# Setup stores of the key rows, keys and values moved from the sync queue to the GpSimd queue, with one semaphore per value store

A Trainium2 kernel in raw Bass, reviewed for correctness before it was run.

## The reference

~~~python
import numpy as np
import jax
import jax.numpy as jnp
def _softmax(x, axis=-1):
    return jax.nn.softmax(x, axis=axis)
def _gelu(x):
    return jax.nn.gelu(x, approximate=True)
def _silu(x):
    return jax.nn.silu(x)
def _sigmoid(x):
    return jax.nn.sigmoid(x)
def _layernorm(x, axis=-1, eps=1e-05):
    m = jnp.mean(x, axis=axis, keepdims=True)
    v = jnp.var(x, axis=axis, keepdims=True)
    return (x - m) / jnp.sqrt(v + eps)
def _scatter_add(tgt, idx, src, axis=0):
    return tgt.at[idx].add(src)
def _segment_sum(src, seg, n):
    return jax.ops.segment_sum(src, seg, n)
kernel_name = 'mk_xattn_ffn_d1_seqx_r2_1772a6'
def setup_inputs(seed: int=0):
    np.random.seed(seed)
    _w = jnp.asarray
    def _rec_inputs():
        import jax
        import jax.numpy as jnp
        _rk = jax.random.key(seed)
        x = -0.0002928 + 1 * jax.random.normal(jax.random.fold_in(_rk, 1), (4, 2048, 512), jnp.float32)
        _lenS = 2048 - jax.random.randint(jax.random.fold_in(_rk, 7), (4,), 0, max(1, 2048 // 4) + 1, jnp.int32)
        _lenS2 = 154 - jax.random.randint(jax.random.fold_in(_rk, 8), (4,), 0, max(1, 154 // 4) + 1, jnp.int32)
        _ctx_1024P = jax.random.normal(jax.random.fold_in(_rk, 11), (4, 16, 512), jnp.float32)
        _ctx_1024c = jax.random.dirichlet(jax.random.fold_in(_rk, 511), 0.3 * jnp.ones((16,), jnp.float32), (4, 154))
        _ctx_1024t = jnp.einsum('bsk,bkd->bsd', _ctx_1024c, _ctx_1024P)
        _ctx_1024t = _ctx_1024t * jax.lax.rsqrt(jnp.mean(jnp.square(_ctx_1024t)) + 1e-12) * 0.953939
        ctx_1024 = -1.39393e-06 + 0.999914 * (_ctx_1024t + 0.3 * jax.random.normal(jax.random.fold_in(_rk, 611), (4, 154, 512), jnp.float32))
        return (x, ctx_1024)
    x, ctx_1024 = _rec_inputs()
    def _L0_xattn_setup():
        import jax, jax.numpy as jnp
        import numpy as np
        import math
        B, T, D = (2, 1024, 512)
        H = 16
        KV = 8
        NREP = H // KV
        DH = D // H
        DEPTH = 12
        LAMBDA_INIT = 0.8 - 0.6 * math.exp(-0.3 * DEPTH)
        EPS = 1e-05
        key = jax.random.key(seed)
        ks = jax.random.split(key, 9)
        s = 0.02
        return {'q': jax.random.normal(ks[0], (B, T, D), jnp.float32), 'k': jax.random.normal(ks[1], (B, T, D), jnp.float32), 'v': jax.random.normal(ks[2], (B, T, D), jnp.float32), 'Wq': jax.random.normal(ks[3], (2 * H * DH, D), jnp.float32) * s, 'Wk': jax.random.normal(ks[4], (2 * KV * DH, D), jnp.float32) * s, 'Wv': jax.random.normal(ks[5], (KV * DH, D), jnp.float32) * s, 'Wo': jax.random.normal(ks[6], (D, D), jnp.float32) * s, 'lam': jnp.asarray(LAMBDA_INIT, jnp.float32), 'g': jnp.ones((D,), jnp.float32)}
    _L0_xattn_all = _L0_xattn_setup()
    _L0_xattn_in = {k: v for k, v in _L0_xattn_all.items() if k in ('Wq', 'Wk', 'Wv', 'Wo', 'lam', 'g')}
    del _L0_xattn_all
    def _L0_ffn_setup():
        import jax, jax.numpy as jnp
        import numpy as np
        LN_EPS = 1e-05
        def layer_norm(x, g, b):
            mu = jnp.mean(x, axis=-1, keepdims=True)
            var = jnp.mean(jnp.square(x - mu), axis=-1, keepdims=True)
            return (x - mu) * jax.lax.rsqrt(var + LN_EPS) * g + b
        def ternary_quant(w):
            scale = 1.0 / jnp.clip(jnp.mean(jnp.abs(w)), 1e-05)
            wq = jnp.clip(jnp.round(w * scale), -1.0, 1.0) / scale
            return w + jax.lax.stop_gradient(wq - w)
        key = jax.random.key(seed)
        ks = jax.random.split(key, 3)
        dim, hidden = (512, 2048)
        B, S = (8, 512)
        x = jax.random.normal(ks[0], (B, S, dim), dtype=jnp.float32)
        w1 = jax.random.normal(ks[1], (hidden, dim), dtype=jnp.float32) * 0.02
        w2 = jax.random.normal(ks[2], (dim, hidden), dtype=jnp.float32) * 0.02
        return {'x': x, 'ln1_g': jnp.ones((dim,), jnp.float32), 'ln1_b': jnp.zeros((dim,), jnp.float32), 'w1': w1, 'b1': jnp.zeros((hidden,), jnp.float32), 'ln2_g': jnp.ones((hidden,), jnp.float32), 'ln2_b': jnp.zeros((hidden,), jnp.float32), 'w2': w2, 'b2': jnp.zeros((dim,), jnp.float32)}
    _L0_ffn_all = _L0_ffn_setup()
    _L0_ffn_in = {k: v for k, v in _L0_ffn_all.items() if k in ('ln1_g', 'ln1_b', 'w1', 'b1', 'ln2_g', 'ln2_b', 'w2', 'b2')}
    del _L0_ffn_all
    return {'x': x, 'ctx_1024': ctx_1024, 'L0_xattn_Wq': _L0_xattn_in['Wq'], 'L0_xattn_Wk': _L0_xattn_in['Wk'], 'L0_xattn_Wv': _L0_xattn_in['Wv'], 'L0_xattn_Wo': _L0_xattn_in['Wo'], 'L0_xattn_lam': _L0_xattn_in['lam'], 'L0_xattn_g': _L0_xattn_in['g'], 'L0_ffn_ln1_g': _L0_ffn_in['ln1_g'], 'L0_ffn_ln1_b': _L0_ffn_in['ln1_b'], 'L0_ffn_w1': _L0_ffn_in['w1'], 'L0_ffn_b1': _L0_ffn_in['b1'], 'L0_ffn_ln2_g': _L0_ffn_in['ln2_g'], 'L0_ffn_ln2_b': _L0_ffn_in['ln2_b'], 'L0_ffn_w2': _L0_ffn_in['w2'], 'L0_ffn_b2': _L0_ffn_in['b2']}
def reference(x, ctx_1024, L0_xattn_Wq, L0_xattn_Wk, L0_xattn_Wv, L0_xattn_Wo, L0_xattn_lam, L0_xattn_g, L0_ffn_ln1_g, L0_ffn_ln1_b, L0_ffn_w1, L0_ffn_b1, L0_ffn_ln2_g, L0_ffn_ln2_b, L0_ffn_w2, L0_ffn_b2):
    import jax
    import jax.numpy as jnp
    def _L0_xattn_ref(q, k, v, Wq, Wk, Wv, Wo, lam, g):
        import jax, jax.numpy as jnp
        import numpy as np
        import math
        B, T, D = (2, 1024, 512)
        H = 16
        KV = 8
        NREP = H // KV
        DH = D // H
        DEPTH = 12
        LAMBDA_INIT = 0.8 - 0.6 * math.exp(-0.3 * DEPTH)
        EPS = 1e-05
        bsz, tgt_len, _ = q.shape
        src_len = k.shape[1]
        qp = q @ Wq.T
        kp = k @ Wk.T
        vp = v @ Wv.T
        q1, q2 = jnp.split(qp, 2, axis=-1)
        k1, k2 = jnp.split(kp, 2, axis=-1)
        q1 = q1.reshape(bsz, tgt_len, H, DH).transpose(0, 2, 1, 3)
        q2 = q2.reshape(bsz, tgt_len, H, DH).transpose(0, 2, 1, 3)
        k1 = k1.reshape(bsz, src_len, KV, DH).transpose(0, 2, 1, 3)
        k2 = k2.reshape(bsz, src_len, KV, DH).transpose(0, 2, 1, 3)
        vh = vp.reshape(bsz, src_len, KV, DH).transpose(0, 2, 1, 3)
        k1 = jnp.repeat(k1, NREP, axis=1)
        k2 = jnp.repeat(k2, NREP, axis=1)
        vh = jnp.repeat(vh, NREP, axis=1)
        scaling = 1.0
        s1 = jnp.einsum('bhtd,bhsd->bhts', q1, k1) * scaling
        s2 = jnp.einsum('bhtd,bhsd->bhts', q2, k2) * scaling
        w1 = jax.nn.softmax(s1.astype(jnp.float32), axis=-1).astype(q.dtype)
        w2 = jax.nn.softmax(s2.astype(jnp.float32), axis=-1).astype(q.dtype)
        w = w1 - lam * w2
        attn = jnp.einsum('bhts,bhsd->bhtd', w, vh)
        attn = attn.transpose(0, 2, 1, 3).reshape(bsz, tgt_len, D)
        rms = jax.lax.rsqrt(jnp.mean(attn * attn, axis=-1, keepdims=True) + EPS)
        attn = attn * rms * g
        attn = attn * (1.0 - LAMBDA_INIT)
        return attn @ Wo.T
    def _L0_ffn_ref(x, ln1_g, ln1_b, w1, b1, ln2_g, ln2_b, w2, b2):
        import jax, jax.numpy as jnp
        import numpy as np
        LN_EPS = 1e-05
        def layer_norm(x, g, b):
            mu = jnp.mean(x, axis=-1, keepdims=True)
            var = jnp.mean(jnp.square(x - mu), axis=-1, keepdims=True)
            return (x - mu) * jax.lax.rsqrt(var + LN_EPS) * g + b
        def ternary_quant(w):
            scale = 1.0 / jnp.clip(jnp.mean(jnp.abs(w)), 1e-05)
            wq = jnp.clip(jnp.round(w * scale), -1.0, 1.0) / scale
            return w + jax.lax.stop_gradient(wq - w)
        h = layer_norm(x, ln1_g, ln1_b)
        h = jnp.einsum('bsd,hd->bsh', h, ternary_quant(w1)) + b1
        h = jax.nn.gelu(h, approximate=False)
        h = layer_norm(h, ln2_g, ln2_b)
        out = jnp.einsum('bsh,dh->bsd', h, ternary_quant(w2)) + b2
        return out
    x = x + _L0_xattn_ref(_layernorm(x, axis=-1), ctx_1024, ctx_1024, L0_xattn_Wq, L0_xattn_Wk, L0_xattn_Wv, L0_xattn_Wo, L0_xattn_lam, L0_xattn_g)
    x = x + _L0_ffn_ref(_layernorm(x, axis=-1), L0_ffn_ln1_g, L0_ffn_ln1_b, L0_ffn_w1, L0_ffn_b1, L0_ffn_ln2_g, L0_ffn_ln2_b, L0_ffn_w2, L0_ffn_b2)
    return x
_drawn_inputs = setup_inputs
def setup_inputs(seed=0):
    import zlib
    import numpy as np
    out = dict(_drawn_inputs(seed))
    spreads = {'L0_xattn_g': (1.0, 0.6),
     'L0_ffn_ln1_g': (1.0, 0.2),
     'L0_ffn_ln1_b': (0.0, 0.1),
     'L0_ffn_b1': (0.0, 0.1),
     'L0_ffn_ln2_g': (1.0, 0.2),
     'L0_ffn_ln2_b': (0.0, 0.1),
     'L0_ffn_b2': (0.0, 0.1)}
    factors = {}
    for name, (base, spread) in spreads.items():
        noise = np.random.default_rng([zlib.crc32(name.encode()), seed]).standard_normal(out[name].shape)
        drawn = base * np.exp(spread * noise) if base else spread * noise
        out[name] = jnp.asarray(drawn.astype(out[name].dtype))
    for name, factor in factors.items():
        out[name] = (out[name] * factor).astype(out[name].dtype)
    return out
~~~

## The kernel before

This version passed the check below.

Parts that the change does not touch are left out, as marked.

~~~python
import math
from contextlib import ExitStack
import concourse.bass as bass
from concourse import mybir
F32 = mybir.dt.float32
F16 = mybir.dt.float16
ALU = mybir.AluOpType
ACT = mybir.ActivationFunctionType
AX = mybir.AxisListType
P = 128
D = 512
KD = D // P
BATCH, T, S = 4, 2048, 154
H, KV, DH = 16, 8, 32
HID = 2048
JH = HID // P
TB = 512
TT = TB // P
NBLK = BATCH * T // TB
BLK_PER_BATCH = T // TB
UNITS = 2 * H
KUNITS = 2 * KV
QM = UNITS * DH // P
UPT = P // DH
SR = S - P
SPAD = P + DH
STK = 3 * DH
STKM = STK + 2
MSCALE = 64.0
WSCALE = 256.0
ASCALE = 16.0
PSCALE = 1024.0
VSCALE = 16.0
OSCALE = PSCALE * VSCALE
EPS = 1e-5
LAMBDA_INIT = 0.8 - 0.6 * math.exp(-0.3 * 12)
UPB = 3
TBLK = -(-UNITS // UPB)
NT = TT * TBLK
ORDER = [m for p in range(QM // 2) for m in (p, p + QM // 2)]
ATTEND = [(w[0], int(w[1:] or 0)) for w in (
    "e2 g f2 y0 y1 s0 q0 z0 z1 y2 s1 v0 s2 h3 v1 s3 i3 v2 y3 s4 a0 v3 s5 q1 z2 v4 s6 a1 q2 v5 z3 s7 q3 v6 a2 v7 a3").split()]
QATT, QEARLY = 4, 7
FLAG = 3
NG = 3
LN1_ROWS_AT = {2: (0,), 3: (1,), 4: (2,), 5: (3,)}
X_HI_AT = {6: (0,), 7: (1,), 8: (2,), 9: (3,)}
X_LO_AT = {7: (0,), 8: (1,), 9: (2,), 10: (3,)}
def tokens(text):
    return [(w[0], int(w[1:])) for w in text.split()]
PE_PROLOGUE = tokens("x0 q0 q1 a0 q2 t0 t1 t2 q3 t3 t4 t5 q4 t6 t7 m0 q5 t8 t9 m1 q6 t10 m2 t11 q7 m3 t12 m4 t13 m5 t14 "
                     "m6 t15 m7 m8 m9 m10 n0")
DVE_PROLOGUE = tokens("x0 a0 t0 t1 t2 t3 t4 t5 t6 t7 t8 m0 t9 t10 t11 m1 t12 t13 m2 t14 t15 m3 m4 m5 m6 m7 m8 m9 m10 n0 n1")
ACT_PROLOGUE = tokens("x0 q0 q1 a0 q2 t0 t1 t2 q3 t3 t4 t5 q4 t6 t7 q5 t8 t9 q6 t10 t11 q7 t12 t13 t14 t15")
POOL_PROLOGUE = tokens("q0 q1 q2 q3 q4 q5 q6 q7")
FIRST = tokens("r1 w0 s0 b0 w1 s1 x1 w2 v0 w3 q0 s2 w4 v1 w5 s3 w6 v2 q1 w7 s4 a0 v3 w8 w9 s5 q2 v4 w10 s6 a1 v5 q3 w11 s7 v6 w12 "
               "a2 v7 w13 a3 w14 w15")
ROUNDED_AHEAD, SIGNS_AHEAD = 3, 2
ROUNDER = 1.5 * 2.0 ** 23
W1_ORDER = (6,) + tuple(n for n in range(16) if n != 6)
W1_CUTS, W2_PIECES = (0, 4, 8, 10, 14, 16), 4
W_PIECES = len(W1_CUTS) - 1 + W2_PIECES
LOADS_AT = {14: (0,), 15: (1,), 16: (2, 3), 17: (4, 5), 18: (6,), 19: (7,), 20: (8,)}
SUMS_BY_ACT, SUMS_BY_DVE = {17: 0, 19: 2, 20: 4, 22: 5, JH * 2: 7}, {18: 1, 20: 3, JH * 2: 6, JH * 2 + 1: 8}
VECTORS_AT = (1, 2, 3, 5, 6)
MAXIMA_AT = (1, 2, 2) + (3,) * (JH - 3)
TLAST = JH - 1
PAIR = 2 * UPT
QDMA = 3 * UPT * 16
def key_unit(slot):
    u = UPT * ORDER[slot // UPT] + slot % UPT
    return u // H * KV + (u % H) // (H // KV)
def maxima_beside(j):
# ... lines 74 to 84 left out
def build(nc, x, ctx, wq, wk, wv, wo, lam, g, ln1_g, ln1_b, w1, b1, ln2_g, ln2_b, w2, b2, out):
    x_blk = x.rearrange("b t d -> (b t) d").rearrange("(c s p) d -> c p s d", s=TT, p=P)
    out_blk = out.rearrange("b t d -> (b t) d").rearrange("(c s p) d -> c p s d", s=TT, p=P)
    k_store = nc.dram_tensor("k_store", (STKM, KUNITS, BATCH, SPAD), F16, kind="Internal").ap()
    v_store = nc.dram_tensor("v_store", (BATCH, P, KV * DH + QM // 2 * P), F32, kind="Internal").ap()
    VM = KV * DH
    with ExitStack() as es:
        def sb(name, shape, dt):
            return es.enter_context(nc.sbuf_tensor(name, shape, dt))
        def sem(name):
            return es.enter_context(nc.semaphore(name))
        ps = es.enter_context(nc.psum_tensor("ps", [P, 8, 512], F32))
        B_SREST, B_Q, B_O, B_L = 4, 5, 6, 7
# ... lines 98 to 109 left out
        B_H = 4
        wqT_hi, wqT_lo = sb("wqT_hi", [P, KD, 2 * H * DH], F16), sb("wqT_lo", [P, KD, 2 * H * DH], F16)
        woT_hi, woT_lo = sb("woT_hi", [P, KD, D], F16), sb("woT_lo", [P, KD, D], F16)
        w1T, w2T = sb("w1T", [P, KD, HID], F16), sb("w2T", [P, JH, D], F16)
# ... lines 114 to 119 left out
        NV = sum(n for _, n in vec_src)
# ... lines 121 to 128 left out
        g2_row, out_const = sb("g2_row", [P, D], F32), sb("out_const", [P, D], F32)
        k_att = sb("k_att", [P, KUNITS, SPAD], F16)
        v_att = sb("v_att", [P, VM + QM // 2 * P], F32)
        stack_raw = sb("stack_raw", [P, UNITS * TB // 2], F32)
        stack = stack_raw[:].bitcast(F16).rearrange("p (u t) -> p u t", u=UNITS)
        ctxT = stack_raw[:, 0:KD * BATCH * S].rearrange("p (k b s) -> p k b s", k=KD, b=BATCH)
        o1 = KD * BATCH * S
        wkT = stack_raw[:, o1:o1 + KD * D].rearrange("p (k n) -> p k n", k=KD)
        wvT = stack_raw[:, o1 + KD * D:o1 + KD * (D + VM)].rearrange("p (k n) -> p k n", k=KD)
        o2 = o1 + KD * (D + VM)
        NSTG = 5
        stage = stack_raw[:, o2:o2 + NSTG * D].rearrange("p (n d) -> p n d", n=NSTG)
        ARENA = 2 * 5 * TB + 3 * TT * D + JH * TB - TT * D
        arena = sb("arena", [P, ARENA], F32)
# ... lines 143 to 181 left out
        sign_first = g2_row[:].bitcast(F16).rearrange("p (n t) -> p n t", n=2)
        k16 = attn_raw[:, 0:KV * BATCH * SPAD // 2].bitcast(F16).rearrange(
            "p (m e b s) -> p m e b s", m=KUNITS // UPT, e=2, b=BATCH)
        vec_rows = sq_acc[0:NV, 0:P]
        v_new = [attn_raw[:, at:at + 3 * TB // 2] for at in (6 * TB, 15 * TB // 2, 0, 3 * TB // 2)]
        v_first, v_second = attn_raw[:, 6 * TB:], attn_raw[:, 0:3 * TB]
        bias_sums = attn_raw[:, 8 * TB:8 * TB + 4 * JH].rearrange("p (e j) -> p e j", e=2)
        krows = k_att[0:2]
        ln2_16 = sb("ln2_16", [P, 2, 2, JH], F16)
        stats = sb("stats", [P, 2, TT, 6], F32)
        gate = sb("gate", [P, 1], F32)
        table = sb("table", [P, 2], F32)
        mv = sb("mv", [P, 2, TT, 2], F32)
        var = sb("var", [P, 4, TT], F32)
        rstd = sb("rstd", [P, 4, TT], F32)
        rms_scale = sb("rms_scale", [P, TT], F32)
        offset1 = sb("offset1", [P, TT], F32)
        mean_g, meansq_g, var_g = sb("mean_g", [P, TT], F32), sb("meansq_g", [P, TT], F32), sb("var_g", [P, TT], F32)
        scale_g, shift_g = sb("scale_g", [P, TT], F32), sb("shift_g", [P, TT], F32)
        s_ident0, s_ident, s_consts = sem("ident_zero"), sem("ident_ready"), sem("consts_ready")
        s_vec, s_vect, s_vecc = sem("vectors_loaded"), sem("vectors_transposed"), sem("vectors_copied")
        s_w = [sem(f"ffn_weights_loaded{n}") for n in range(W_PIECES)]
        s_stage = [sem(f"stage_loaded{n}") for n in range(NSTG)]
        s_tile, s_tile_hi, s_tile_out = sem("tile_transposed"), sem("tile_hi"), sem("tile_out")
        s_gcol = sem("g_scaled")
        s_kv, s_k_hi, s_k_lo = sem("kv_product"), sem("k_hi"), sem("k_lo")
        s_kst, s_vst = sem("k_stored"), [sem("v_stored0"), sem("v_stored1")]
        s_krst, s_vnew = sem("key_rows_stored"), sem("v_new")
        s_krows, s_v0 = sem("key_rows"), sem("v_cleared")
        s_aabs = sem("abs_summed_by_scalar")
        s_abs, s_abssum, s_scale = sem("abs_summed"), sem("abs_total"), sem("scale_step")
        s_round, s_sign, s_ternT, s_ternC = (sem(n) for n in (
            "weights_rounded", "sign_ready", "ternary_transposed", "ternary_copied"))
        s_w2 = sem("w2_transposed")
        s_b1ln, s_l2, s_pick, s_lnrow, s_lncopy, s_spread, s_bias, s_rows = (sem(n) for n in (
            "b1ln_split", "ln2_split", "pick_ready", "ln2_product", "ln2_copied", "ln2_spread", "bias_ready", "rows_ready"))
        s_xin, s_xres, s_katt, s_vatt = (sem(n) for n in (
            "x_in_loaded", "x_res_loaded", "k_att_loaded", "v_att_loaded"))
        s_st1, s_ag1, s_var1, s_rstd1, s_xhat1 = (sem(n) for n in (
            "ln1_stats", "ln1_aggr", "ln1_var", "ln1_rstd", "ln1_rows"))
        s_off1 = sem("ln1_offsets")
        s_xt, s_xt_hi, s_xt_lo = sem("x_transposed"), sem("x_hi"), sem("x_lo")
        s_xr_hi, s_xr32, s_xr_lo, s_xd = sem("x_rows_hi"), sem("x_rows_f32"), sem("x_rows_lo"), sem("x_rows_transposed")
        s_q, s_q_hi, s_q_lo = sem("q_product"), sem("q_hi"), sem("q_lo")
        s_pair_seen = sem("q_pair_seen")
        s_qst = [sem("even_pair_stacked"), sem("odd_pair_stacked")]
        s_t, s_tmax, s_nmhi, s_nmlo, s_nmt, s_nmc, s_nmst = (sem(n) for n in (
            "row_scores", "row_max", "negmax_hi", "negmax_lo", "negmax_transposed", "negmax_copied", "negmax_stacked"))
# ... lines 230 to 242 left out
        s_gstep, s_gscaled = sem("gelu_ln_small_step"), sem("gelu_ln_scaled")
        tiles = [(ctx[b, r:r + n, :], n, "ctx", (b, r)) for b in range(BATCH) for r, n in ((0, P), (P, SR))]
        tiles += [(wk[r * P:(r + 1) * P, :], P, "wk", r) for r in range(D // P)]
        tiles += [(wv[r * P:(r + 1) * P, :], P, "wv", r) for r in range(VM // P)]
        tiles += [(wo[r * P:(r + 1) * P, :], P, "wo", r) for r in range(KD)]
        tiles += [(wq[r * P:(r + 1) * P, :], P, "wq", r) for r in range(QM)]
        N_KV_TILES = 2 * BATCH + D // P + VM // P
        KGRP = [(m, pair) for m in range(KUNITS * DH // P) for pair in range(BATCH // 2)]
        NTERN = 2 * JH
        NVEC = len(vec_src) + 2
        T_KEYS, T_VALUES = 2 * BATCH + D // P, N_KV_TILES + 2
        TERN_BANK = (0, 1, 2, 4)
        def x_bank(c, tt):
            return (B_Q, B_O, B_L, B_Q)[tt] if c else tt
        VEC_AT = N_KV_TILES - 3
        def keys_beside(n):
            return [g for g in range(len(KGRP)) if T_KEYS + g // 2 == n]
        def values_beside(n):
            return [b for b in range(BATCH) if T_VALUES + b == n]
        def ternary_bank(n):
            return TERN_BANK[n % 4]
# ... lines 264 to 275 left out
        def weight_piece(g):
            n1 = len(W1_CUTS) - 1
            if g < n1:
                r0, r1 = W1_CUTS[g], W1_CUTS[g + 1]
                dst = w1_region(r0, r1)
                return dst, dst.rearrange("p (r d) -> p r d", d=D), w1.rearrange("(r p) d -> p r d", p=P)[:, r0:r1, :], (0, g)
            r = g - n1
            dst = gg_raw[:, r * HID:(r + 1) * HID]
            return dst, dst, w2.rearrange("(r p) h -> r p h", p=P)[r], (1, r)
        def natural(n):
            if n < JH:
                return w1_region(W1_ORDER[n], W1_ORDER[n] + 1), 0
            q, r = divmod(n - JH, KD)
            return gg_raw[:, r * HID + q * D:r * HID + (q + 1) * D], 1
        def sign_tile(n):
            if n < JH:
                return signs[:, (n + 8) % 16]
            return natural(n - 2)[0].bitcast(F16)[:, 0:D] if n >= JH + 2 else sign_first[:, n - JH]
        block = es.enter_context(nc.Block())
        @block.sync
        def _(sp):
            def store_keys(m):
                sp.wait_ge(s_k_lo, 2 * m + 2)
                for c3, e in enumerate((0, 0, 1)):
                    dst = k_store[DH * c3:DH * c3 + DH, UPT * m:UPT * m + UPT, :, :]
                    sp.dma_start(dst.rearrange("d u b s -> u d (b s)"), k16[:, m, e, :, :].rearrange(
                        "p b s -> p (b s)")).then_inc(s_kst, 16)
            def setup():
                for n, (src, rows, _, _) in enumerate(tiles):
                    if n >= NSTG:
                        sp.wait_ge(s_tile, n - NSTG + 1)
                    sp.dma_start(stage[0:rows, n % NSTG, :], src).then_inc(s_stage[n % NSTG], 16)
                    if n == VEC_AT:
                        for at, (src, n_rows) in zip(vec_at, vec_src):
                            sp.dma_start(vec_rows[at:at + n_rows, :], src.rearrange("(k p) -> k p", p=P)).then_inc(s_vec, 16)
                        sp.dma_start(neglam[:], lam.rearrange("(a b) -> a b", a=1).broadcast_to([P, 1])).then_inc(s_vec, 16)
                        sp.dma_start(out_const[:], b2.rearrange("(a d) -> a d", a=1).broadcast_to([P, D])).then_inc(s_vec, 16)
                    if n == N_KV_TILES - 1:
                        load_x_in(0)
                    for piece in LOADS_AT.get(n, ()):
                        _, dst, src, _ = weight_piece(piece)
                        sp.dma_start(dst, src).then_inc(s_w[piece], 16)
                    if n == N_KV_TILES:
                        sp.wait_ge(s_krows, 2)
                        for b in range(BATCH):
                            sp.dma_start(k_store[STK:STKM, :, b, :], krows).then_inc(s_krst, 16)
                    if 0 <= n - T_KEYS - NSTG < KUNITS // UPT:
                        store_keys(n - T_KEYS - NSTG)
                    b = n - T_VALUES - NSTG
                    if 0 <= b < BATCH:
                        sp.wait_ge(s_vnew, 9 * b + 9)
                        sp.dma_start(v_store[b], v_new[b]).then_inc(s_vst[b % 2], 16)
                sp.wait_ge(s_krst, 16 * BATCH)
                sp.wait_ge(s_kst, 16 * 3 * KUNITS // UPT)
                for half in range(2):
                    sp.wait_ge(s_vst[half], 16 * BATCH // 2)
                load_keys(0)
                load_values(0)
            def load_keys(b):
                if b:
                    wait(sp, s_s, b * BLK_PER_BATCH, 2 * QM, 0)
                sp.dma_start(k_att[0:STKM], k_store[:, :, b, :]).then_inc(s_katt, 16)
            def load_values(b):
                if b:
                    wait(sp, s_pv, b * BLK_PER_BATCH, QM, 0)
                sp.dma_start(v_att[:], v_store[b]).then_inc(s_vatt, 16)
            def load_x_in(c):
                if c <= 2:
                    wait(sp, s_xt, c, TT, 0)
                else:
                    wait(sp, s_xr_lo, c - 2, TT, 0)
                if c >= 2:
                    wait(sp, s_pv, c - 1, QM, 0)
                sp.dma_start(x_in if c >= 2 else x_in0, x_blk[c]).then_inc(s_xin, 16)
            def transpose_ternary(n):
                sp.wait_ge(s_sign, n + 1)
                sp.dma_start_transpose(ternary_out(n)[0], sign_tile(n)).then_inc(s_w2, 16)
# ... lines 353 to 356 left out
            def stack_queries(c, p, before):
                wait(sp, s_q_lo, c, QM, 2 * p + 2)
                if before is not None:
                    sp.sem_inc(s_pair_seen, 1)
                    wait(sp, s_s, before, 2 * QM, 4 * p + 4)
                for i in range(UPT):
                    slots = stack[:, PAIR * p:PAIR * (p + 1), :].rearrange("p (n i) t -> p n i t", n=2)
                    for c3, e in enumerate((0, 1, 0)):
                        sp.dma_start(slots[DH * c3:DH * c3 + DH, :, i, :],
                                     q_pair[p % 2][DH * i:DH * i + DH, :, e, :]).then_inc(s_qst[p % 2], 16)
            def transpose_rows(c):
                wait(sp, s_q, c - 1, QM, QM)
# ... lines 369 to 372 left out
            def stack_maxima(c):
                wait(sp, s_nmc, c, 1, 1)
                for e in range(2):
                    sp.dma_start(stack[STK + e:STK + e + 1, :, :],
                                 negmaxT[UNITS * e:UNITS * (e + 1), :]).then_inc(s_nmst, 16)
            def store(c, tt):
                wait(sp, s_out, c, TT, tt + 1)
                sp.dma_start(out_blk[c][:, tt, :], x_res[:, tt, :]).then_inc(s_stored[tt], 16)
            def iteration(i):
# ... lines 382 to 387 left out
                if i == 0:
                    for p, (n0, n1) in enumerate(((0, 9), (9, 12))):
                        for n in range(n0, n1):
                            transpose_ternary(JH + n)
# ... lines 392 to 403 left out
                        stack_queries(i + 1, p, i)
                    if i + 2 < NBLK:
                        transpose_rows(i + 2)
                    stack_maxima(i + 1)
            setup()
            for p in range(QM // 2):
                stack_queries(0, p, None)
                if p == 0:
                    load_x_in(1)
            sp.wait_ge(s_sign, JH - 2)
            for tt in range(TT):
                load_x_res(0, tt)
            stack_maxima(0)
            for i in range(NBLK):
                iteration(i)
            for tt in range(TT):
                store(NBLK - 1, tt)
            for tt in range(TT):
                sp.wait_ge(s_stored[tt], NBLK * 16)
        @block.gpsimd
        def _(pool):
            def setup():
                pool.memset(ident[:], 0.0).then_inc(s_ident0, 1)
                pool.wait_ge(s_ident0, 1)
                pool.affine_select(out=ident[:], in_=ident[:], compare_op=ALU.not_equal, fill=1.0, base=0,
                                   pattern=[[-1, P]], channel_multiplier=1).then_inc(s_ident, 1)
                pool.memset(neghalf[:], -0.5).then_inc(s_ident, 1)
                pool.wait_ge(s_ident, 2)
            def power(slot, ready, done, c):
                wait(pool, ready, c, 1, 1)
                pool.tensor_tensor(rstd[:, slot, :], var[:, slot, :], neghalf[:], ALU.pow).then_inc(done, 1)
            def power_half(c, n):
                cols = slice(n * TT // 2, (n + 1) * TT // 2)
                wait(pool, s_var3, c, 2, n + 1)
                pool.tensor_tensor(rstd[:, 2, cols], var[:, 2, cols], neghalf[:, cols], ALU.pow).then_inc(s_rstd3, 1)
            def q_lo(c, n):
                wait(pool, s_q_hi, c, QM, n + 1)
                pair = q_pair[n // 2 % 2]
                pool.tensor_tensor(pair[:, n % 2, 1, :], q32[:, n % 2, :], pair[:, n % 2, 0, :],
                                   ALU.subtract).then_inc(s_q_lo, 1)
            def sum_squares(c, mp):
                if mp == 0:
                    return
                wait(pool, s_sq, c, KD, mp + 1)
                if mp == 1:
                    wait(pool, s_rms, c, 1, 0)
                    pool.tensor_tensor(sq_acc[:], attn_sq[:, 0, :], attn_sq[:, 1, :], ALU.add).then_inc(s_sqsum, 1)
                else:
                    wait(pool, s_sqsum, c, KD - 1, mp - 1)
                    pool.tensor_tensor(sq_acc[:], sq_acc[:], attn_sq[:, mp % 2, :], ALU.add).then_inc(s_sqsum, 1)
            def add_constant(c, tts):
                wait(pool, s_xhat2, c, TT, TT)
                if c == 0:
                    pool.wait_ge(s_rows, 2)
                for tt in tts:
                    pool.tensor_tensor(x_res[:, tt, :], x_res[:, tt, :], out_const[:], ALU.add).then_inc(s_const, 1)
            def sum_gelu(c, j):
                wait(pool, s_gsq, c, JH, j + 1)
                if j == 1:
                    wait(pool, s_sums, c, 1, 0)
                    wait(pool, s_ol2, c, KD, KD)
                    for e, src in ((0, gelu_t), (1, gsq_t)):
                        ins = pool.tensor_tensor(acc[:, e, :], src[:, 0, :], src[:, 1, :], ALU.add)
                else:
                    wait(pool, s_acc, c, JH - 1, j - 1)
                    for e, src in ((0, gelu_t), (1, gsq_t)):
                        ins = pool.tensor_tensor(acc[:, e, :], acc[:, e, :], src[:, j % NG, :], ALU.add)
                ins.then_inc(s_acc, 1)
            def iteration(i):
# ... lines 473 to 478 left out
                        power(3, s_gln, s_rstd4, i - 1)
                    elif what == "a":
                        sum_squares(i, n)
                    elif what == "q" and ahead:
                        q_lo(i + 1, n)
                power(1, s_var2, s_rstd2, i)
                power_half(i, 0)
                if ahead:
                    q_lo(i + 1, QATT)
                power_half(i, 1)
                wait(pool, s_xhat2, i, TT, TT)
                if ahead2:
                    power(0, s_var1, s_rstd1, i + 2)
                if ahead:
                    for n in range(QATT + 1, QM):
                        q_lo(i + 1, n)
                for j in range(JH):
                    if j:
                        sum_gelu(i, j)
            setup()
            power(0, s_var1, s_rstd1, 0)
            for what, n in POOL_PROLOGUE:
                if what == "q":
                    q_lo(0, n)
            for i in range(NBLK):
                iteration(i)
            add_constant(NBLK - 1, range(TT))
            power(3, s_gln, s_rstd4, NBLK - 1)
        @block.scalar
        def _(act):
            def setup():
                act.wait_ge(s_consts, 1)
                for n, (_, rows, kind, at) in enumerate(tiles):
                    act.wait_ge(s_tile, n + 1)
                    bank = ps[:, n % 4, :].rearrange("p (k r) -> p k r", k=KD)
                    if kind == "ctx":
                        b, r = at
                        act.copy(ctxT[:, :, b, r:r + rows], bank[:, :, 0:rows]).then_inc(s_tile_hi, 1)
                    elif kind in ("wk", "wv"):
                        dst = wkT if kind == "wk" else wvT
                        act.copy(dst[:, :, at * P:(at + 1) * P], bank).then_inc(s_tile_hi, 1)
                    elif kind == "wq":
                        act.mul(wqT_hi[:, :, at * P:(at + 1) * P], bank, WSCALE).then_inc(s_tile_hi, 1)
# ... lines 522 to 527 left out
                    for g in keys_beside(n):
# ... lines 529 to 532 left out
                        src = ps[:, 4 + g % 2, 0:2 * S].rearrange("p (b s) -> p b s", b=2)
                        act.copy(k16[:, m, 0, 2 * pair:2 * pair + 2, 0:S], src).then_inc(s_k_hi, 1)
                    if n in SUMS_BY_ACT:
                        weight_sum(n)
            def weight_sum(n):
# ... lines 538 to 545 left out
                if n not in range(len(tiles)):
                    act.wait_ge(s_kst, 16 * 3 * KUNITS // UPT)
                    abs_out = attn_raw[:, 4 * TB:6 * TB].bitcast(F16)
                act.activation(abs_out, src, ACT.Abs, accum_out=wabs[:, w, col:col + 1]).then_inc(s_aabs, 1)
# ... lines 550 to 601 left out
            def gelu(c, j):
                wait(act, s_f1, c, JH, j + 1)
                if j == 0:
                    wait(act, s_f2, c, TT, 0)
                if j >= NG:
                    wait(act, s_acc, c, JH - 1, max(1, j - NG))
                    wait(act, s_gg_lo, c, JH, j - NG + 1)
                act.activation(gelu_t[:, j % NG, :], ps[:, B_H + j % 2, :], ACT.Gelu, bias=bias1[:, j:j + 1],
                               scale=wstep[:, 0:1]).then_inc(s_gelu, 1)
                wait(act, s_gelu, c, JH, j + 1)
                act.activation(gg16[:, j, 0, :], gelu_t[:, j % NG, :], ACT.Identity,
                               scale=g2_col[:, j:j + 1]).then_inc(s_gg_hi, 1)
                act.activation(gsq_t[:, j % NG, :], gelu_t[:, j % NG, :], ACT.Square).then_inc(s_gsq, 1)
            def ternary_sign(n):
                src, _ = natural(n)
                act.wait_ge(s_round, n + 1)
                if n == 0:
                    act.wait_ge(s_kst, 16 * 3 * KUNITS // UPT)
                elif n in (4, 7):
                    act.wait_ge(s_vst[n // 7], 16)
                elif n == 8:
                    act.wait_ge(s_vst[0], 32)
                    act.wait_ge(s_vst[1], 32)
                elif n >= JH + 2:
                    act.wait_ge(s_sign, n - 1)
                act.activation(sign_tile(n), src, ACT.Sign, bias=rounder[:, 0:1]).then_inc(s_sign, 1)
            def ternary_copy(n):
                for ahead in range(SIGNS_AHEAD) if n == 0 else ():
                    ternary_sign(ahead)
                if n + SIGNS_AHEAD < JH:
                    ternary_sign(n + SIGNS_AHEAD)
                act.wait_ge(s_ternT, n + 1)
                dst, src = ternary_out(n)
                act.copy(dst, src).then_inc(s_ternC, 1)
            def ln1_rows(c, tts):
                wait(act, s_off1, c - 2, 1, 1)
                for tt in tts:
                    act.activation(x_in[:, tt, :], x_in[:, tt, :], ACT.Identity, bias=offset1[:, tt:tt + 1],
                                   scale=rstd[:, 0, tt:tt + 1]).then_inc(s_xr32, 1)
            def x_rows_hi(c, tts):
                for tt in tts:
                    wait(act, s_xr32, c - 2, TT, tt + 1)
                    act.copy(x_split(tt)[:, 0, :], x_in[:, tt, :]).then_inc(s_xr_hi, 1)
            def load_table(function):
# ... lines 646 to 689 left out
        def _(dve):
# ... lines 691 to 697 left out
            def setup():
                dve.memset(ones[:], 1.0)
                dve.memset(ones_rest[:], 0.0)
                dve.memset(krows, MSCALE)
                dve.memset(k16.rearrange("p m e b s -> p (m e b) s")[:, :, S:SPAD], 0.0)
                dve.memset(table[:], 0.0)
                dve.memset(rounder[:], -ROUNDER)
                dve.memset(wabs[:], 0.0)
                dve.memset(v_first, 0.0).then_inc(s_v0, 1)
                dve.wait_ge(s_v0, 1)
                for i in range(UPT):
                    dve.memset(ones_rest[DH * i:DH * i + SR, DH * i:DH * i + DH], 1.0 / PSCALE)
                dve.memset(krows[:, :, S:SPAD], 0.0).then_inc(s_krows, 2)
                dve.wait_ge(s_ident, 2)
                dve.tensor_copy(ident16[:], ident[:]).then_inc(s_consts, 1)
                for n, (_, rows, kind, at) in enumerate(tiles):
                    bank = ps[:, n % 4, :].rearrange("p (k r) -> p k r", k=KD)
                    if n == N_KV_TILES - 1:
                        vector_columns()
                    if kind == "wq":
# ... lines 718 to 728 left out
                    for g in keys_beside(n):
                        m, pair = KGRP[g]
                        dve.wait_ge(s_k_hi, g + 1)
                        src = ps[:, 4 + g % 2, 0:2 * S].rearrange("p (b s) -> p b s", b=2)
                        dve.tensor_tensor(k16[:, m, 1, 2 * pair:2 * pair + 2, 0:S], src,
                                          k16[:, m, 0, 2 * pair:2 * pair + 2, 0:S], ALU.subtract).then_inc(s_k_lo, 1)
                    if n in SUMS_BY_DVE:
                        weight_sum(n)
                    if n == N_KV_TILES + 2:
                        ln1_stats(0)
                    if n == N_KV_TILES + 3:
                        ln1_rows(0)
                    for b in values_beside(n):
                        dve.wait_ge(s_kv, len(KGRP) + b + 1)
                        if b == 2:
                            dve.wait_ge(s_kst, 16 * 3 * KUNITS // UPT)
                            dve.memset(v_second, 0.0).then_inc(s_v0, 1)
                            dve.wait_ge(s_v0, 2)
                        bank = ps[:, 6 + b % 2, :]
                        dve.tensor_scalar(v_new[b][:, 0:VM], bank[:, 0:VM], OSCALE, None, ALU.mult).then_inc(s_vnew, 1)
                        for e in range(2):
                            if e:
                                dve.wait_ge(s_vnew, 9 * b + 5)
                            for i in range(UPT):
                                rows = slice(DH * i, DH * i + SR)
                                src = bank[rows, VM:2 * VM].rearrange("p (m e d) -> p m e d", e=2, d=DH)[:, :, i // 2, :]
                                hi, lo = (v_new[b][rows, VM:].bitcast(F16).rearrange(
                                    "p (h m e d) -> p h m e d", h=2, e=UPT, d=DH)[:, h, :, i, :] for h in range(2))
                                if e == 0:
                                    dve.tensor_scalar(hi, src, VSCALE, None, ALU.mult).then_inc(s_vnew, 1)
                                else:
                                    dve.scalar_tensor_tensor(lo, src, VSCALE, hi, ALU.mult, ALU.subtract).then_inc(s_vnew, 1)
            def weight_sum(n):
                g = SUMS_BY_DVE[n]
# ... lines 763 to 765 left out
            def weight_scales():
# ... lines 767 to 786 left out
                dve.reciprocal(wstep[:], wscale[:]).then_inc(s_scale, 1)
                dve.wait_ge(s_kst, 16 * 3 * KUNITS // UPT)
            def ternary(n):
                src, w = natural(n)
# ... lines 791 to 895 left out
            def mid_rows(c, ahead2):
# ... lines 897 to 904 left out
                wait(dve, s_xres, c, 16 * TT, 16 * TT)
                def mid(half):
                    for tt in (2 * half, 2 * half + 1):
                        wait(dve, s_wo, c, TT, tt + 1)
                        dve.scalar_tensor_tensor(x_res[:, tt, :], ps[:, tt, :], rms_scale[:, tt:tt + 1],
                                                 x_res[:, tt, :], ALU.mult, ALU.add).then_inc(s_mid, 1)
                def variances(half):
                    tts = slice(2 * half, 2 * half + 2)
                    for tt in (2 * half, 2 * half + 1):
                        wait(dve, s_mid, c, TT, tt + 1)
                        dve.bn_stats(stats[:, 1, tt, :], x_res[:, tt, :]).then_inc(s_st2, 1)
                    wait(dve, s_st2, c, TT, 2 * half + 2)
                    dve.memset(gate[:], 0.0)
                    for tt in (2 * half, 2 * half + 1):
                        ins = dve.bn_aggr(mv[:, 1, tt, :], stats[:, 1, tt, :])
                    ins.then_inc(s_ag2, 1)
                    wait(dve, s_ag2, c, 2, half + 1)
                    dve.tensor_scalar(var[:, 2, tts], mv[:, 1, tts, 1], 1.0 + EPS, EPS * EPS, ALU.mult,
                                      ALU.add).then_inc(s_var3, 1)
# ... lines 924 to 940 left out
            def gelu_norm(c):
                G = 4
# ... lines 943 to 1039 left out
        def _(pe):
            def setup():
                pe.wait_ge(s_ident, 2)
                for n, (_, rows, kind, at) in enumerate(tiles):
                    pe.wait_ge(s_stage[n % NSTG], 16 * (n // NSTG + 1))
                    if n >= 4:
                        pe.wait_ge(s_tile_hi, n - 3)
# ... lines 1047 to 1049 left out
                    for k in range(KD):
                        ins = pe.transpose(ps[:, n % 4, k * P:k * P + rows], stage[0:rows, n % NSTG, k * P:(k + 1) * P],
                                           ident[0:rows, 0:rows])
                    ins.then_inc(s_tile, 1)
                    if n == N_KV_TILES - 1:
                        pe.wait_ge(s_vec, 16 * NVEC)
                        pe.transpose(ps[:, 7, 0:NV], vec_rows, ident[0:NV, 0:NV]).then_inc(s_vect, 1)
                    for g in keys_beside(n):
                        m, pair = KGRP[g]
                        if g == 0:
                            pe.wait_ge(s_tile_hi, T_KEYS)
                        if g >= 2:
                            pe.wait_ge(s_k_lo, g - 1)
                        for k in range(KD):
                            ins = pe.matmul(ps[:, 4 + g % 2, 0:2 * S], wkT[:, k, m * P:(m + 1) * P],
                                            ctxT[:, k, 2 * pair:2 * pair + 2, :], start=(k == 0), stop=(k == KD - 1))
                        ins.then_inc(s_kv, 1)
                    for b in values_beside(n):
                        if b == 0:
                            pe.wait_ge(s_tile_hi, N_KV_TILES)
                            pe.wait_ge(s_vecc, 1)
                        if b >= 2:
                            pe.wait_ge(s_vnew, 9 * (b - 1))
                        bank = ps[:, 6 + b % 2, :]
                        for k in range(KD):
                            pe.matmul(bank[:, 0:VM], ctxT[:, k, b, 0:P], wvT[:, k, :], start=(k == 0), stop=(k == KD - 1))
                        for k in range(KD):
                            for i in range(UPT):
                                ins = pe.matmul(bank[DH * i:DH * i + SR, VM:2 * VM], ctxT[:, k, b, P:S], wvT[:, k, :],
                                                start=(k == 0), stop=(k == KD - 1))
                        ins.then_inc(s_kv, 1)
                pe.wait_ge(s_consts, 1)
                pe.wait_ge(s_vnew, 9 * BATCH)
                pe.wait_ge(s_tile_hi, len(tiles))
                pe.wait_ge(s_tile_out, sum(t[2] in ("wq", "wo") for t in tiles))
                pe.wait_ge(s_k_lo, len(KGRP))
            def weight_totals():
                pe.wait_ge(s_abs, len(SUMS_BY_DVE))
# ... lines 1088 to 1110 left out
            def output_vectors(j):
# ... lines 1112 to 1118 left out
                elif j == VECTORS_AT[3]:
# ... lines 1120 to 1123 left out
                    ins.then_inc(s_spread, 1)
            def split_product(dst, w_hi, w_lo, r_hi, r_lo, first, last):
                pe.matmul(dst, w_hi, r_hi, start=first, stop=False)
                pe.matmul(dst, w_hi, r_lo, start=False, stop=False)
                return pe.matmul(dst, w_lo, r_hi, start=False, stop=last)
            def x_transposes(c, tts=range(TT)):
# ... lines 1130 to 1369 left out
_INS = ["x", "ctx_1024", "L0_xattn_Wq", "L0_xattn_Wk", "L0_xattn_Wv", "L0_xattn_Wo", "L0_xattn_lam", "L0_xattn_g",
        "L0_ffn_ln1_g", "L0_ffn_ln1_b", "L0_ffn_w1", "L0_ffn_b1", "L0_ffn_ln2_g", "L0_ffn_ln2_b", "L0_ffn_w2",
        "L0_ffn_b2"]
def kernel(**inputs):
# ... lines 1374 to 1378 left out
    for name in _INS:
# ... lines 1380 to 1383 left out
        args.append(nc.dram_tensor(f"in_{name}", a.shape, mybir.dt.from_np(a.dtype), kind="ExternalInput").ap())
    out = nc.dram_tensor("out", (BATCH, T, D), F32, kind="ExternalOutput").ap()
# ... lines 1386 to 1388 left out
~~~

## The change

The sync engine loads the tiles and FFN weights during setup, and it also stalled on DVE progress in order to spill the split keys and packed values to `k_store` and `v_store`. The change issues those spills from the otherwise idle GpSimd queue, so the sync engine can keep loads flowing. The value stores now follow each other without the sync engine's tile waits between them, and each batch gets its own `s_vst[b]`. The waits on the value stores are rewritten to match.

~~~diff
--- before.py
+++ after.py
@@ -204,9 +204,9 @@
         s_stage = [sem(f"stage_loaded{n}") for n in range(NSTG)]
         s_tile, s_tile_hi, s_tile_out = sem("tile_transposed"), sem("tile_hi"), sem("tile_out")
         s_gcol = sem("g_scaled")
         s_kv, s_k_hi, s_k_lo = sem("kv_product"), sem("k_hi"), sem("k_lo")
-        s_kst, s_vst = sem("k_stored"), [sem("v_stored0"), sem("v_stored1")]
+        s_kst, s_vst = sem("k_stored"), [sem(f"v_stored{b}") for b in range(BATCH)]
         s_krst, s_vnew = sem("key_rows_stored"), sem("v_new")
         s_krows, s_v0 = sem("key_rows"), sem("v_cleared")
         s_aabs = sem("abs_summed_by_scalar")
         s_abs, s_abssum, s_scale = sem("abs_summed"), sem("abs_total"), sem("scale_step")
@@ -293,14 +293,8 @@
             return natural(n - 2)[0].bitcast(F16)[:, 0:D] if n >= JH + 2 else sign_first[:, n - JH]
         block = es.enter_context(nc.Block())
         @block.sync
         def _(sp):
-            def store_keys(m):
-                sp.wait_ge(s_k_lo, 2 * m + 2)
-                for c3, e in enumerate((0, 0, 1)):
-                    dst = k_store[DH * c3:DH * c3 + DH, UPT * m:UPT * m + UPT, :, :]
-                    sp.dma_start(dst.rearrange("d u b s -> u d (b s)"), k16[:, m, e, :, :].rearrange(
-                        "p b s -> p (b s)")).then_inc(s_kst, 16)
             def setup():
                 for n, (src, rows, _, _) in enumerate(tiles):
                     if n >= NSTG:
                         sp.wait_ge(s_tile, n - NSTG + 1)
@@ -314,22 +308,12 @@
                         load_x_in(0)
                     for piece in LOADS_AT.get(n, ()):
                         _, dst, src, _ = weight_piece(piece)
                         sp.dma_start(dst, src).then_inc(s_w[piece], 16)
-                    if n == N_KV_TILES:
-                        sp.wait_ge(s_krows, 2)
-                        for b in range(BATCH):
-                            sp.dma_start(k_store[STK:STKM, :, b, :], krows).then_inc(s_krst, 16)
-                    if 0 <= n - T_KEYS - NSTG < KUNITS // UPT:
-                        store_keys(n - T_KEYS - NSTG)
-                    b = n - T_VALUES - NSTG
-                    if 0 <= b < BATCH:
-                        sp.wait_ge(s_vnew, 9 * b + 9)
-                        sp.dma_start(v_store[b], v_new[b]).then_inc(s_vst[b % 2], 16)
                 sp.wait_ge(s_krst, 16 * BATCH)
                 sp.wait_ge(s_kst, 16 * 3 * KUNITS // UPT)
-                for half in range(2):
-                    sp.wait_ge(s_vst[half], 16 * BATCH // 2)
+                for b in range(BATCH):
+                    sp.wait_ge(s_vst[b], 16)
                 load_keys(0)
                 load_values(0)
             def load_keys(b):
                 if b:
@@ -421,15 +405,29 @@
             for tt in range(TT):
                 sp.wait_ge(s_stored[tt], NBLK * 16)
         @block.gpsimd
         def _(pool):
+            def store_keys(m):
+                pool.wait_ge(s_k_lo, 2 * m + 2)
+                for c3, e in enumerate((0, 0, 1)):
+                    dst = k_store[DH * c3:DH * c3 + DH, UPT * m:UPT * m + UPT, :, :]
+                    pool.dma_start(dst.rearrange("d u b s -> u d (b s)"), k16[:, m, e, :, :].rearrange(
+                        "p b s -> p (b s)")).then_inc(s_kst, 16)
             def setup():
                 pool.memset(ident[:], 0.0).then_inc(s_ident0, 1)
                 pool.wait_ge(s_ident0, 1)
                 pool.affine_select(out=ident[:], in_=ident[:], compare_op=ALU.not_equal, fill=1.0, base=0,
                                    pattern=[[-1, P]], channel_multiplier=1).then_inc(s_ident, 1)
                 pool.memset(neghalf[:], -0.5).then_inc(s_ident, 1)
                 pool.wait_ge(s_ident, 2)
+                pool.wait_ge(s_krows, 2)
+                for b in range(BATCH):
+                    pool.dma_start(k_store[STK:STKM, :, b, :], krows).then_inc(s_krst, 16)
+                for m in range(KUNITS // UPT):
+                    store_keys(m)
+            def store_values(b):
+                pool.wait_ge(s_vnew, 9 * b + 9)
+                pool.dma_start(v_store[b], v_new[b]).then_inc(s_vst[b], 16)
             def power(slot, ready, done, c):
                 wait(pool, ready, c, 1, 1)
                 pool.tensor_tensor(rstd[:, slot, :], var[:, slot, :], neghalf[:], ALU.pow).then_inc(done, 1)
             def power_half(c, n):
@@ -496,8 +494,10 @@
                     if j:
                         sum_gelu(i, j)
             setup()
             power(0, s_var1, s_rstd1, 0)
+            for b in range(BATCH):
+                store_values(b)
             for what, n in POOL_PROLOGUE:
                 if what == "q":
                     q_lo(0, n)
             for i in range(NBLK):
@@ -619,10 +619,10 @@
                     act.wait_ge(s_kst, 16 * 3 * KUNITS // UPT)
                 elif n in (4, 7):
                     act.wait_ge(s_vst[n // 7], 16)
                 elif n == 8:
-                    act.wait_ge(s_vst[0], 32)
-                    act.wait_ge(s_vst[1], 32)
+                    act.wait_ge(s_vst[2], 16)
+                    act.wait_ge(s_vst[3], 16)
                 elif n >= JH + 2:
                     act.wait_ge(s_sign, n - 1)
                 act.activation(sign_tile(n), src, ACT.Sign, bias=rounder[:, 0:1]).then_inc(s_sign, 1)
             def ternary_copy(n):
~~~

## The check

The check is the build for the chip, then a run in the instruction-level simulator with its race detector on. The run must end, and the outputs must be finite and agree with the reference within bounds. The ways it can end:

A. it passes
B. a data race: two accesses to the same memory (SBUF, PSUM or DRAM) that nothing orders, a PSUM bank conflict among them
C. a semaphore race: a wait that different increments can meet, or an increment or clear that is not ordered with a wait and can change what the wait sees
D. deadlock or hang: instructions wait on each other for ever, whether the build finds the cycle, the simulator stops, or the run times out
E. NaN or inf turns up in an output or on the way
F. wrong values: finite, but they differ from the reference by more than the check allows
G. a read of memory that was never written or still holds another tile's data, or an access out of bounds
H. the build refuses the kernel: no space, an operand or instruction that the hardware rules do not allow, or a check of the builder such as low-precision accumulation
I. the chip stops the program with an error

## The review, before the run

**Deadlock over the new Pool order.** Pool now runs ident, `krows` stores, four `store_keys`, `power(0, ...)`, four `store_values`, then `q_lo`.
- `pool.wait_ge(s_krows, 2)` comes after both `s_ident` increments, and DVE raises `s_krows` before its own `dve.wait_ge(s_ident, 2)`. There is no cycle.
- The last `store_keys` needs `s_k_lo` at 8. KGRP has 4 × 2 = 8 groups, at tiles 12 to 15 (`T_KEYS` = 12), so DVE reaches 8 at tile 15.
- `power` feeds `ln1_rows(0)` at tile 17 and follows `ln1_stats(0)` at tile 16. Both come after tile 15, so Pool arrives without needing anything later.
- DVE at b == 2 (tile 18) waits for `s_kst` at 16·3·16//4 = 192. Those 12 DMAs stand before `power` in Pool's stream.
- `store_values(b)` needs `s_vnew` at 9b+9. DVE gives 1+4+4 = 9 per batch and finishes at tile 19, with no need of any `q_lo`.

**Semaphore counts.** `s_krst` gets 4·16 = 64 and is waited at 64. `s_kst` is waited only at its full 192, so twelve DMAs sharing it are harmless. Each `s_vst[b]` gets one DMA and is waited at 16. The Trainium skill's DMA page says completions of two DMAs in flight can mix on one semaphore. With the value stores back to back on Pool, separate semaphores are the right choice.

**Reuse of `attn_raw`.** `k16` spans 0 to 5·TB. The four `v_new` slices start at 6, 7.5, 0 and 1.5 TB. Sign tiles sit at `(n + 8) % 16`, half a TB each.
- n = 0 writes at 4 TB, over `k16`, after the `s_kst` wait.
- n = 4 writes at 6 TB: `s_vst[4 // 7]` = `s_vst[0]`.
- n = 7 writes at 7.5 TB: `s_vst[1]`.
- n = 8 starts at 0 and n = 11 reaches 1.5 TB. Both lie behind `s_vst[2]` and `s_vst[3]`.
- `v_second` is cleared only after all key stores have landed.

**DRAM ordering.** SP still waits for `s_krst`, `s_kst` and all four `s_vst[b]` before `load_keys(0)` and `load_values(0)`. The key stores fill rows 0–95, the `krows` stores 96–97, and 4·4 units cover all 16. `krows` lives in `k_att`, whose next writer is `load_keys(0)`, behind `s_krst`.

**Ordering lost on SP.** SP no longer waits for `s_krows`, `s_k_lo` or `s_vnew` among its loads.
- Stage slots keep `s_tile` at n−4, which proves PE has read tile n−5.
- `s_krows` is implied for SP from tile 9: `s_tile` at 5 needs `s_tile_hi`, and ACT begins with `act.wait_ge(s_consts, 1)`, which follows DVE's memsets.
- Weight pieces 6, 7 and 8 at tiles 18 to 20 used to follow `s_k_lo` at 2, 4 and 6. They write `gg_raw`. The visible key work touches `k16`, `ctxT`, `wkT` and PSUM instead.
- The last weight piece is at tile 20, before the first old `s_vnew` wait at tile 21.

**Legality of Pool DMA.** Source and destination dtypes match (F16 or F32), so there is no cast. The access patterns are unchanged. Key stores have 128 runs of 1280 bytes, `krows` stores 32 runs of 320 bytes, and value stores 128 runs of 3072 bytes. That is 4·32 + 12·128 + 4·128 = 2176 runs in all, which is modest for the descriptor carveout that the skill's SBUF page describes. Two more semaphores should fit: the listing shows roughly 80, plus a dozen hidden lines, against the 256 on the core, of which some are reserved.

**Visibility to the stores.** ACT writes the hi half and raises `s_k_hi`; DVE waits, writes the lo half and raises `s_k_lo`; Pool waits for that. The pad memsets precede these on DVE, and Pool has also waited for `s_krows`. The bytes stored are unchanged, so numerics do not move.

**Least trusted place.** The hidden lines deserve the least trust: a remaining `s_vst` wait at 32 would hang, an alias of `gg_raw` could lose its order, and a shrunken descriptor scratch could refuse Pool DMA. Every visible wait on `s_vst` is at 16, and no visible line suggests the other two.

Chances: A 0.87, B 0.04, C 0.01, D 0.03, E 0.005, F 0.01, G 0.005, H 0.025, I 0.005.

Forecast: A.

## The result

The version passed the check. It also gave the right result on a Trainium2 chip.

## An earlier try

An earlier version of this change failed with a semaphore race:

~~~text
SemaphoreRace: Activation (I-3402) waits for semaphore $128 v_stored0 >= 16, which can be met by Pool (I-1627) (incremented it to 16) and also by Pool (I-1631) (incremented it to 32): on hardware the wait may pass after either.
~~~

From that version to this one:

~~~diff
--- before.py
+++ after.py
@@ -199,19 +199,19 @@
         mean_g, meansq_g, var_g = sb("mean_g", [P, TT], F32), sb("meansq_g", [P, TT], F32), sb("var_g", [P, TT], F32)
         scale_g, shift_g = sb("scale_g", [P, TT], F32), sb("shift_g", [P, TT], F32)
         s_ident0, s_ident, s_consts = sem("ident_zero"), sem("ident_ready"), sem("consts_ready")
         s_vec, s_vect, s_vecc = sem("vectors_loaded"), sem("vectors_transposed"), sem("vectors_copied")
         s_w = [sem(f"ffn_weights_loaded{n}") for n in range(W_PIECES)]
         s_stage = [sem(f"stage_loaded{n}") for n in range(NSTG)]
         s_tile, s_tile_hi, s_tile_out = sem("tile_transposed"), sem("tile_hi"), sem("tile_out")
         s_gcol = sem("g_scaled")
         s_kv, s_k_hi, s_k_lo = sem("kv_product"), sem("k_hi"), sem("k_lo")
-        s_kst, s_vst = sem("k_stored"), [sem("v_stored0"), sem("v_stored1")]
+        s_kst, s_vst = sem("k_stored"), [sem(f"v_stored{b}") for b in range(BATCH)]
         s_krst, s_vnew = sem("key_rows_stored"), sem("v_new")
         s_krows, s_v0 = sem("key_rows"), sem("v_cleared")
         s_aabs = sem("abs_summed_by_scalar")
         s_abs, s_abssum, s_scale = sem("abs_summed"), sem("abs_total"), sem("scale_step")
         s_round, s_sign, s_ternT, s_ternC = (sem(n) for n in (
             "weights_rounded", "sign_ready", "ternary_transposed", "ternary_copied"))
         s_w2 = sem("w2_transposed")
         s_b1ln, s_l2, s_pick, s_lnrow, s_lncopy, s_spread, s_bias, s_rows = (sem(n) for n in (
             "b1ln_split", "ln2_split", "pick_ready", "ln2_product", "ln2_copied", "ln2_spread", "bias_ready", "rows_ready"))
@@ -305,20 +305,20 @@
                         sp.dma_start(neglam[:], lam.rearrange("(a b) -> a b", a=1).broadcast_to([P, 1])).then_inc(s_vec, 16)
                         sp.dma_start(out_const[:], b2.rearrange("(a d) -> a d", a=1).broadcast_to([P, D])).then_inc(s_vec, 16)
                     if n == N_KV_TILES - 1:
                         load_x_in(0)
                     for piece in LOADS_AT.get(n, ()):
                         _, dst, src, _ = weight_piece(piece)
                         sp.dma_start(dst, src).then_inc(s_w[piece], 16)
                 sp.wait_ge(s_krst, 16 * BATCH)
                 sp.wait_ge(s_kst, 16 * 3 * KUNITS // UPT)
-                for half in range(2):
-                    sp.wait_ge(s_vst[half], 16 * BATCH // 2)
+                for b in range(BATCH):
+                    sp.wait_ge(s_vst[b], 16)
                 load_keys(0)
                 load_values(0)
             def load_keys(b):
                 if b:
                     wait(sp, s_s, b * BLK_PER_BATCH, 2 * QM, 0)
                 sp.dma_start(k_att[0:STKM], k_store[:, :, b, :]).then_inc(s_katt, 16)
             def load_values(b):
                 if b:
                     wait(sp, s_pv, b * BLK_PER_BATCH, QM, 0)
@@ -420,19 +420,19 @@
                 pool.memset(neghalf[:], -0.5).then_inc(s_ident, 1)
                 pool.wait_ge(s_ident, 2)
                 pool.wait_ge(s_krows, 2)
                 for b in range(BATCH):
                     pool.dma_start(k_store[STK:STKM, :, b, :], krows).then_inc(s_krst, 16)
                 for m in range(KUNITS // UPT):
                     store_keys(m)
             def store_values(b):
                 pool.wait_ge(s_vnew, 9 * b + 9)
-                pool.dma_start(v_store[b], v_new[b]).then_inc(s_vst[b % 2], 16)
+                pool.dma_start(v_store[b], v_new[b]).then_inc(s_vst[b], 16)
             def power(slot, ready, done, c):
                 wait(pool, ready, c, 1, 1)
                 pool.tensor_tensor(rstd[:, slot, :], var[:, slot, :], neghalf[:], ALU.pow).then_inc(done, 1)
             def power_half(c, n):
                 cols = slice(n * TT // 2, (n + 1) * TT // 2)
                 wait(pool, s_var3, c, 2, n + 1)
                 pool.tensor_tensor(rstd[:, 2, cols], var[:, 2, cols], neghalf[:, cols], ALU.pow).then_inc(s_rstd3, 1)
             def q_lo(c, n):
                 wait(pool, s_q_hi, c, QM, n + 1)
@@ -614,20 +614,20 @@
                 act.activation(gsq_t[:, j % NG, :], gelu_t[:, j % NG, :], ACT.Square).then_inc(s_gsq, 1)
             def ternary_sign(n):
                 src, _ = natural(n)
                 act.wait_ge(s_round, n + 1)
                 if n == 0:
                     act.wait_ge(s_kst, 16 * 3 * KUNITS // UPT)
                 elif n in (4, 7):
                     act.wait_ge(s_vst[n // 7], 16)
                 elif n == 8:
-                    act.wait_ge(s_vst[0], 32)
-                    act.wait_ge(s_vst[1], 32)
+                    act.wait_ge(s_vst[2], 16)
+                    act.wait_ge(s_vst[3], 16)
                 elif n >= JH + 2:
                     act.wait_ge(s_sign, n - 1)
                 act.activation(sign_tile(n), src, ACT.Sign, bias=rounder[:, 0:1]).then_inc(s_sign, 1)
             def ternary_copy(n):
                 for ahead in range(SIGNS_AHEAD) if n == 0 else ():
                     ternary_sign(ahead)
                 if n + SIGNS_AHEAD < JH:
                     ternary_sign(n + SIGNS_AHEAD)
                 act.wait_ge(s_ternT, n + 1)
~~~

## Which parts matter

Each of these was run through the same check:

- the change without its part at lines 208 to 208 (from `s_kst, s_vst = sem("k_stored"), [sem("v_stored0"), sem("v_stored1")]`) of the kernel before: was refused by the build ("IndexError: list index out of range /   line 1386, in kernel: build(nc, *args, out) /   line 295, in build: @block.sync")

## Why

**The value-store semaphores.** This is where the change could break, and the earlier try decides it. That try had the stores on Pool already, but with `.then_inc(s_vst[b % 2], 16)`. With BATCH = 4, `v_stored0` then took two increments: b = 0 raised it to 16 and b = 2 to 32.

ACT waits at `act.wait_ge(s_vst[n // 7], 16)`, which for n = 4 is `s_vst[0]` at 16. The tool reported that this wait "can be met by Pool (I-1627) (incremented it to 16) and also by Pool (I-1631) (incremented it to 32)". If early increments of the store of b = 2 fill part of that count, nothing in it says that the store of b = 0 has finished reading `v_new[0]`.

On the layout worked out in the review, sign tile n = 4 lands at 6·TB, where `v_new[0]` begins, so the wait guards real data. The wait for n = 7 on `s_vst[1]` had the same shape, though the message names only the first.

The later version gives each store its own semaphore, `sem(f"v_stored{b}") for b in range(BATCH)`. Each gets one increment of 16 and every visible wait on it is for 16, so only one store can meet each wait. The waits for n = 8 became `s_vst[2]` and `s_vst[3]` at 16, which cover the slices at 0 and 1.5·TB. SP waits for all four before `load_values(0)`.

These changes to the semaphores and their waits are the whole difference between the two tries, and the race is gone. The full-count waits at 32 were not what the tool named.

**The part left out.** Keeping the two-entry list while indexing by b stops the build with an IndexError inside the sync block. That shows that the declaration and its uses belong together. It says nothing about the race.

**Key stores.** All twelve share `s_kst`, which is safe because every visible wait is for the full 16·3·16//4 = 192. Each group starts after `pool.wait_ge(s_k_lo, 2 * m + 2)`, so both batch pairs of that m have been split into hi and lo.

**The order on Pool.** The stores of `krows` and keys come first, then `power(0, s_var1, s_rstd1, 0)`, then the value stores. On DVE, the b = 2 branch at tile 18 waits for `s_kst` at 192 before it produces the third batch of `s_vnew`.
- Had the key stores stood after `store_values` on Pool, Pool would wait at `store_values(2)` for `s_vnew` at 27. DVE would be waiting, earlier in its own stream, for key stores still ahead of Pool. That is a deadlock (not run).
- Had `store_values` stood before `power`, Pool would wait at `store_values(1)` for `s_vnew` at 18. DVE reaches that count at tile 17 only after `ln1_rows(0)` in the same trip. That function presumably needs `s_rstd1` from `power`; its body is left out, so this is likely but not shown (not run).

In the order written, `s_k_lo` reaches 8 by tile 15, before any of these waits.

**DRAM hand-over.** SP reads `k_store` and `v_store` only after `s_krst` at 64, `s_kst` at 192 and each `s_vst[b]` at 16. The move to another queue therefore does not loosen the read after write.

**Not settled.** The kernel before the change also shared two semaphores, with the stores issued from SP, and passed with the same ACT waits at 16. The lines printed do not show what made that acceptable to the detector. Nor does any run isolate the Pool order or the removal of the `s_krows`, `s_k_lo` and `s_vnew` waits from SP's loads. Those rest on reading and on the passing result.

## On a chip

The Trainium skill's page "DMA: Bandwidth & Descriptors" says that a DMA's increment of 16 arrives piecemeal from up to 16 engines, so the order in which several stores finish can differ between a simulated run and a chip. One semaphore per value store, and full-count waits for the key stores, do not depend on that order. The chip run gave the right result, but nothing shown tells how many timings it covered.

## The review in hindsight

The forecast of A was right. The step that decided it was the count "Each `s_vst[b]` gets one DMA and is waited at 16", with the remark that for value stores back to back on Pool "separate semaphores are the right choice". The earlier try confirms exactly that: with two shared semaphores the same stores drew a semaphore race on the ACT wait at 16.

The review also separated this from `s_kst`, which is shared but "waited only at its full 192". It tied each ACT wait to the slice it protects, at n = 4, 7 and 8. Its walk through Pool's order against DVE's waits found no cycle in the visible lines, though the bodies of `ln1_stats` and `ln1_rows` are left out.

One gap remains. The review did not ask why sharing two semaphores had passed on SP with the same waits at 16. That question bears on how much the split mattered, though the printed lines do not answer it.

## What to carry to other kernels

When DMAs move to another queue, list for each semaphore every increment and every wait, and look for a wait below the full count when more than one DMA increments it. When such DMAs can be in flight together, give each its own semaphore if a consumer needs that one transfer, or wait for the full total when it needs them all. Then place the new queue's waits in code order against the engines that feed it, so that no store stands behind a wait that needs the store itself.
